# A change to a kernel

A Trainium2 kernel in raw Bass. Each change is traced through the code before it is run; then its result is given, and at the end why.

## The inputs

The reference program's inputs, by name, type and shape:

~~~text
L0_attn_a_hidden_states: float32 [8, 1024, 256]
L0_attn_a_mu_x: float32 [256]
L0_attn_a_W_x1: float32 [160, 256]
L0_attn_a_W_x2: float32 [256, 160]
L0_attn_a_x_bias: float32 [5, 256]
L0_attn_a_W_r: float32 [128, 256]
L0_attn_a_W_k: float32 [128, 256]
L0_attn_a_W_v: float32 [256, 256]
L0_attn_a_W_g: float32 [256, 256]
L0_attn_a_A_w: float32 [64, 256]
L0_attn_a_B_w: float32 [128, 64]
L0_attn_a_b_w: float32 [128]
L0_attn_a_bonus: float32 [4, 32]
L0_attn_a_gn_weight: float32 [256]
L0_attn_a_gn_bias: float32 [256]
L0_attn_a_W_o: float32 [256, 256]
L0_attn_b_Wqkv: float32 [256, 768]
L0_attn_b_bqkv: float32 [768]
L0_attn_b_Wout: float32 [256, 256]
L0_attn_b_bout: float32 [256]
L0_ffn_fast_b: float32 [16, 16]
L0_ffn_w_fc: float32 [1024, 256]
L0_ffn_w_proj: float32 [256, 1024]
L0_ffn_u: float32 [1024, 16]
L0_ffn_v: float32 [16, 256]
L0_ffn_gate: float32 []
~~~

## The kernel

This version passes the check below. Parts that the changes do not touch are left out, as marked.

~~~python
import math
from contextlib import ExitStack
import numpy as np
from concourse import mybir
F32 = mybir.dt.float32
F32R = mybir.dt.float32r
ALU = mybir.AluOpType
ACT = mybir.ActivationFunctionType
AX = mybir.AxisListType
P = 128
BATCH, SEQ, DIM = 8, 1024, 256
KT = DIM // P
TOKENS = BATCH * SEQ
TILES = TOKENS // P
BANK = 512
CHUNK = BANK
CT = CHUNK // P
CHUNKS = TOKENS // CHUNK
EPS = 1e-5
HEADS_A, KD, VD, LOWRANK, GATERANK, MIXES = 4, 128, 256, 32, 64, 5
HK, HV = KD // HEADS_A, VD // HEADS_A
SUB = 32
DIAG = 6
TREE = 7
HIDDEN, RANK = 1024, 16
HT = HIDDEN // P
HEADS, HD, GROUP = 16, 16, 4
GROUPS = HEADS // GROUP
QB = SEQ // P
HALVES = SEQ // BANK
MAIN = 3 * HD
BIASROWS = 4 * QB
SHIFTROW = 96
STACK = SHIFTROW + 2
def round12(a):
    m, e = np.frexp(np.asarray(a, np.float64))
    return np.ldexp(np.rint(m * 4096) / 4096, e).astype(np.float32)
def hi_lo(a):
    hi = round12(a)
    return hi, round12(a - hi)
def slopes():
    start = 2 ** (-2 ** (-(math.log2(HEADS) - 3)))
    return np.asarray([start ** i for i in range(HEADS)], dtype=np.float32)
SLOPE_LO = [h for h in range(HEADS) if hi_lo(slopes()[h])[1] != 0]
# ... lines 45 to 58 left out
    kbias, diag = [], []
# ... lines 60 to 68 left out
    def __init__(self, sem):
        self.sem, self.items, self.count, self.reached = sem, [], 0, {}
    def do(self, issue):
        self.items.append([issue, None, 0])
    def wait(self, *tokens):
        for sem, value in tokens:
            if self.reached.get(sem.name, 0) < value:
                self.reached[sem.name] = value
                self.items.append([None, sem, value])
    def mark(self):
        last = self.items[-1]
        if last[1] is None:
            self.count += 1
            last[1], last[2] = self.sem, 1
            self.marked = (self.sem, self.count)
        return self.marked
    def emit(self, engine):
        for issue, sem, value in self.items:
# ... lines 87 to 94 left out
    def __init__(self, sem):
        self.sem, self.count = sem, 0
    def start(self, queue, out, in_):
        self.count += 16
        queue.items.append([lambda e: e.dma_start(out, in_), self.sem, 16])
        return (self.sem, self.count)
class Slot:
    def __init__(self, buf):
        self.buf, self.read = buf, ()
class Ring:
    def __init__(self, bufs):
        self.slots, self.n = [Slot(b) for b in bufs], 0
    def take(self):
        self.n += 1
        return self.slots[(self.n - 1) % len(self.slots)]
def matmul(pe, out, lhsT, rhs, start=True, stop=True, tile=None):
    if tile is None:
        pe.do(lambda e: e.matmul(out, lhsT, rhs, start=start, stop=stop))
    else:
        pe.do(lambda e: e.matmul(out, lhsT, rhs, start=start, stop=stop, tile_position=tile))
def transpose(pe, out, in_, ident):
    pe.do(lambda e: e.transpose(out, in_, ident))
def activation(act, out, in_, func, bias=0.0, scale=1.0):
    act.do(lambda e: e.activation(out, in_, func, bias=bias, scale=scale))
def copy(q, out, in_):
    q.do(lambda e: e.tensor_copy(out, in_))
def act_copy(act, out, in_):
    act.do(lambda e: e.activation(out, in_, ACT.Copy))
def tensor2(q, out, a, b, op):
    q.do(lambda e: e.tensor_tensor(out, a, b, op))
def scalar2(q, out, in_, s1, s2, op0, op1):
    q.do(lambda e: e.tensor_scalar(out, in_, s1, s2, op0, op1))
def scalar1(q, out, in_, s1, op0):
    q.do(lambda e: e.tensor_scalar(out, in_, s1, None, op0))
def fused(dve, out, in0, scalar, in1, op0, op1):
    dve.do(lambda e: e.scalar_tensor_tensor(out=out, in0=in0, scalar=scalar, in1=in1, op0=op0, op1=op1))
def reduce(dve, out, in_, op, negate=False, absolute=False):
    dve.do(lambda e: e.tensor_reduce(out, in_, axis=AX.X, op=op, negate=negate, apply_absolute_value=absolute))
def memset(q, out, value):
    q.do(lambda e: e.memset(out, value))
def spread(ap, n):
    return ap.unsqueeze(len(ap.shape)).to_broadcast(list(ap.shape) + [n])
def words(ap):
    return ap.bitcast(F32)
def together(*steps):
    steps = [s for s in steps if s is not None]
    while steps:
        for s in list(steps):
            if next(s, steps) is steps:
                steps.remove(s)
class Core:
    def __init__(self, nc, ctx):
        self.nc = nc
        sem = lambda n: ctx.enter_context(nc.semaphore(n))
        self.pe, self.act, self.dve = Queue(sem("pe_done")), Queue(sem("act_done")), Queue(sem("dve_done"))
        self.pool, self.sp = Queue(sem("pool_done")), Queue(sem("sp_done"))
        self.banks = ctx.enter_context(nc.psum_tensor("banks", [P, 8, BANK], F32))
    def run(self):
        with self.nc.Block() as block:
            block.sync(self.sp.emit)
            block.tensor(self.pe.emit)
            block.scalar(self.act.emit)
            block.vector(self.dve.emit)
            block.gpsimd(self.pool.emit)
class Normalizer:
    def __init__(self, core, sb, name, tiles):
        self.core, self.tiles = core, tiles
        self.stats = sb(f"{name}_stats", [P, tiles, 6])
        self.mean_var = sb(f"{name}_mean_var", [P, tiles, 2])
        self.rstd = sb(f"{name}_rstd", [P, tiles])
        self.minus_half = sb(f"{name}_minus_half", [P, tiles])
        memset(core.pool, self.minus_half[:, :], -0.5)
        self.ready = core.pool.mark()
        self.applied = ()
    def statistics(self, x, first, arrived):
        dve, pool = self.core.dve, self.core.pool
        dve.wait(*arrived, *self.applied)
        for i in range(self.tiles):
            dve.do(lambda e, i=i: e.bn_stats(self.stats[:, i, :], x[:, first + i, :]))
        dve.wait(dve.mark())
        for i in range(self.tiles):
            dve.do(lambda e, i=i: e.bn_aggr(self.mean_var[:, i, :], self.stats[:, i, :]))
        pool.wait(self.ready, dve.mark())
        scalar1(pool, self.rstd[:, :], self.mean_var[:, :, 1], EPS, ALU.add)
        pool.wait(pool.mark())
        tensor2(pool, self.rstd[:, :], self.rstd[:, :], self.minus_half[:, :], ALU.pow)
        return pool.mark()
    def scale(self, out, x, first, i):
        scalar2(self.core.dve, out, x[:, first + i, :], self.mean_var[:, i, 0:1], self.rstd[:, i:i + 1],
                ALU.subtract, ALU.mult)
def recurrent_mixer(core, x, x_dram, d):
    nc, pe, act, dve, pool, sp, banks = core.nc, core.pe, core.act, core.dve, core.pool, core.sp, core.banks
    with ExitStack() as ctx:
        sb = lambda n, s, dt=F32: ctx.enter_context(nc.sbuf_tensor("a_" + n, s, dt))
        lane = lambda n: Lane(ctx.enter_context(nc.semaphore("a_" + n)))
        C2 = 2 * SUB
        ident, mask = sb("ident", [P, P]), sb("mask", [P, DIAG * SUB])
        mu_x, x_bias = sb("mu_x", [P, KT]), sb("x_bias", [P, MIXES, KT])
        w_x1 = sb("w_x1", [P, KT, 2 * P])
        w_x2 = sb("w_x2", [P, MIXES, DIM])
        w_r, w_k = sb("w_r", [P, KT, KD]), sb("w_k", [P, KT, KD])
        w_v, w_g, w_o = sb("w_v", [P, KT, VD]), sb("w_g", [P, KT, VD]), sb("w_o", [P, KT, DIM])
        w_a, w_b = sb("w_a", [P, KT, GATERANK]), sb("w_b", [GATERANK, KD])
        b_w, bonus = sb("b_w", [P, 1]), sb("bonus", [P, 1])
        gn_w, gn_b = sb("gn_w", [P, VD]), sb("gn_b", [P, VD])
        xn = Ring([sb(f"xn{i}", [P, DIM]) for i in range(4)])
        xn_t = [sb(f"xn_t{i}", [P, KT, 1 + CHUNK]) for i in range(2)]
        delta = sb("delta", [P, KT, CHUNK])
        z = sb("z", [P, 2, CHUNK])
# ... lines 204 to 211 left out
        k_bonus = sb("k_bonus", [P, CHUNK])
        v = [sb(f"v{i}", [P, CT, VD]) for i in range(2)]
        g_tanh = sb("g_tanh", [P, CT, VD])
        gate = [sb(f"gate{i}", [P, CT, VD]) for i in range(2)]
        masked = sb("masked", [P, HEADS_A, DIAG * SUB])
        diag = sb("diag", [P, HEADS_A, SUB])
        pair = Ring([sb(f"pair{i}", [P, HEADS_A, P]) for i in range(2)])
        k_tok = Ring([sb(f"k_tok{i}", [P, P]) for i in range(2)])
        state = [sb(f"state{i}", [P, VD]) for i in range(2)]
        o = sb("o", [P, CT, VD])
        o_sq = sb("o_sq", [P, CT, VD])
        o_t = sb("o_t", [P, KT, CHUNK])
        sums, rstd, half = sb("sums", [P, CT * HEADS_A]), sb("rstd", [P, CT * HEADS_A]), sb("half", [P, CT * HEADS_A])
        weights, x_lanes = lane("weights"), [lane(f"x{c}") for c in range(CHUNKS)]
        for w in (w_x1, w_x2):
            memset(pool, w[:], 0.0)
        sp.wait(pool.mark())
        tiled = lambda ap: ap.rearrange("(k p) n -> p k n", p=P)
        column = lambda ap: ap.rearrange("(p a) -> p a", a=1)
        x_view = x_dram.rearrange("b (t p) c -> p (b t) c", p=P)
        x_here = []
        def load_x(c):
            x_here.append(x_lanes[c].start(sp, x[:, c * CT:(c + 1) * CT, :], x_view[:, c * CT:(c + 1) * CT, :]))
        load_x(0)
        weights.start(sp, ident[:, :], d["c_ident"])
        weights.start(sp, mu_x[:, :], d["mu_x"])
# ... lines 238 to 247 left out
        weights.start(sp, mask[:, :], d["c_mask"])
        weights.start(sp, gn_w[:, :], d["gn_weight"].partition_broadcast(P))
        loaded = weights.start(sp, gn_b[:, :], d["gn_bias"].partition_broadcast(P))
        for c in range(1, CHUNKS):
            load_x(c)
        for s in pair.slots:
            memset(pool, s.buf[:], 0.0)
        for s in state:
# ... lines 256 to 258 left out
        norm = Normalizer(core, sb, "norm", CT)
        for e in (pe, act, dve, pool):
            e.wait(loaded, zeroed)
        bank = lambda i: banks[:, i, :]
        front, back = Ring([bank(0), bank(1)]), Ring([bank(2), bank(3)])
        products = Slot(banks[:, 4:8, :])
        done = {}
        got = lambda what, c: done.get((what, c), ())
        def prepare(c):
            par, first = c % 2, c * CT
            xt, q0, k0, dec = xn_t[par], q[par], k[par], decay[par]
            rstd_done = norm.statistics(x, first, [x_here[c]])
            dve.wait(rstd_done)
            slots = []
            for i in range(CT):
                s = xn.take()
                dve.wait(*s.read)
                norm.scale(s.buf[:, :], x, first, i)
                slots.append((s, dve.mark()))
            norm.applied = (dve.mark(),)
            yield
# ... lines 280 to 329 left out
            def project(w, s, mixed, rows=P):
                b = front.take()
                pe.wait(mixed, *b.read)
                for kt in range(KT):
                    matmul(pe, b.buf[0:rows, :], w[:, kt, :], s.buf[:, kt, :], kt == 0, kt == KT - 1)
                s.read = (pe.mark(),)
                return b, pe.mark()
# ... lines 337 to 362 left out
            for n, w in ((3, w_v), (4, w_g)):
                s, mixed = mix_in(n)
                yield
                for half_chunk in range(CT // 2):
# ... lines 367 to 380 left out
                    else:
                        act.wait(pe.mark(), *got("gated", c - 1))
                        activation(act, g_tanh[:, two, :], bank2, ACT.Tanh, scale=0.5)
                        dve.wait(act.mark(), *got("out", c - 2))
                        fused(dve, gate[par][:, two, :], g_tanh[:, two, :], 1.0, bank2, ALU.add, ALU.mult)
                        b.read = (dve.mark(),)
                if n == 3:
                    done["v", c] = (act.mark(),)
                    yield
            done["mus", c] = (pe.mark(),)
            done["gated", c] = (dve.mark(),)
            done["mixed", c] = (pool.mark(), dve.mark())
        def recur(c):
            par, first = c % 2, c * CT
            qs, ks = [q[par]] + q_up[1:], [k[par]] + k_up[1:]
            dec = decay[par]
            offset = [0]
# ... lines 398 to 422 left out
                yield
            levelled = [stepped, key, kept, ready[0]]
            pe.wait(*levelled, *got("v", c))
            for i in range(CT):
                tok = i * P
                first_of_sequence = (c * CT + i) % QB == 0
                now, then = (c * CT + i) % 2, (c * CT + i + 1) % 2
                pe.wait(*products.read)
                for part in range(DIAG):
                    kk, qq = (k_bonus, qs[0]) if part == 0 else (ks[part - 1], qs[part - 1])
# ... lines 433 to 450 left out
                b = back.take()
                pe.wait(*b.read)
                transpose(pe, b.buf[:, 0:P], ks[TREE][:, tok:tok + P], ident[:, :])
                kt_slot = k_tok.take()
                act.wait(pe.mark(), *kt_slot.read)
                act_copy(act, kt_slot.buf[:, :], b.buf[:, 0:P])
                k_turned = act.mark()
                b.read = (k_turned,)
                s = pair.take()
                dve.wait(multiplied, *got("summed", 0))
                tensor2(dve, masked[:, :, :], products.buf[:, :, 0:off],
                        mask[:, :].unsqueeze(1).to_broadcast([P, HEADS_A, off]), ALU.mult)
                dve.wait(dve.mark(), *got("placed", 0))
                reduce(dve, diag[:, :, :], masked[:, :, :].rearrange("p h (l t) -> p h t l", l=DIAG), ALU.add)
                summed = dve.mark()
                done["summed", 0] = (summed,)
                act.wait(multiplied, summed, *s.read)
                act_copy(act, s.buf[0:SUB, :, SUB:C2], products.buf[0:SUB, :, off:off + SUB])
                act_copy(act, s.buf[C2:C2 + SUB, :, C2 + SUB:P], products.buf[C2:C2 + SUB, :, off:off + SUB])
                act_copy(act, s.buf[0:C2, :, C2:P], products.buf[0:C2, :, off + SUB:off + SUB + C2])
                products.read = (summed, act.mark())
                for j in range(P // SUB):
                    act_copy(act, s.buf[j * SUB:(j + 1) * SUB, :, j * SUB:(j + 1) * SUB],
                             diag[j * SUB:(j + 1) * SUB, :, :])
                placed = act.mark()
                done["placed", 0] = (placed,)
                yield
                b = back.take()
                pe.wait(*b.read, *got("state", 0))
                if not first_of_sequence:
                    matmul(pe, b.buf[:, 0:VD], qs[TREE][:, tok:tok + P], state[now][:, :], True, False)
                pe.wait(placed)
                for h in range(HEADS_A):
                    matmul(pe, b.buf[:, h * HV:(h + 1) * HV], s.buf[:, h, :], v[par][:, i, h * HV:(h + 1) * HV],
                           first_of_sequence, first_of_sequence or h == HEADS_A - 1)
                s.read = (pe.mark(),)
                act.wait(pe.mark(), *got("o_read", c - 1))
                act_copy(act, o[:, i, :], b.buf[:, 0:VD])
                o_read_out = act.mark()
                b.read = (o_read_out,)
                b = back.take()
                pe.wait(k_turned, *b.read)
                for h in range(HEADS_A):
                    r = h * HK
                    matmul(pe, b.buf[r:r + HK, 0:HV], kt_slot.buf[:, r:r + HK], v[par][:, i, h * HV:(h + 1) * HV],
                           tile=(0, r))
                kt_slot.read = (pe.mark(),)
                dve.wait(pe.mark())
                for h in range(HEADS_A):
                    r, cols = h * HK, slice(h * HV, (h + 1) * HV)
                    if first_of_sequence:
                        copy(dve, state[then][r:r + HK, cols], b.buf[r:r + HK, 0:HV])
                    else:
                        fused(dve, state[then][r:r + HK, cols], state[now][r:r + HK, cols],
                              totals[TREE][r:r + HK, i:i + 1], b.buf[r:r + HK, 0:HV], ALU.mult, ALU.add)
                b.read = (dve.mark(),)
                done["state", 0] = (dve.mark(),)
                dve.wait(dve.mark())
                yield
            done["recurred", c] = (pe.mark(), dve.mark(), act.mark())
            groups = lambda ap: ap.rearrange("p t (h n) -> p (t h) n", n=HV)
            dve.wait(o_read_out)
            reduce(dve, sums[:, :], groups(o[:, :, :]), ALU.add)
            dve.wait(dve.mark())
            scalar1(dve, sums[:, :], sums[:, :], 1.0 / HV, ALU.mult)
# ... lines 516 to 534 left out
            pool.wait(pool.mark())
            tensor2(pool, o[:, :, :], o[:, :, :], wide(gn_b[:, :]), ALU.add)
            dve.wait(pool.mark())
            fused(dve, o[:, :, :], o[:, :, :], 0.5, gate[par][:, :, :], ALU.mult, ALU.mult)
            out_ready = dve.mark()
            yield
            pe.wait(out_ready)
# ... lines 542 to 551 left out
            for i in range(CT):
                b = back.take()
                pe.wait(turned, *b.read)
                for kt in range(KT):
                    matmul(pe, b.buf[:, 0:DIM], o_t[:, kt, i * P:(i + 1) * P], w_o[:, kt, :], kt == 0, kt == KT - 1)
                dve.wait(pe.mark())
                tensor2(dve, x[:, first + i, :], x[:, first + i, :], b.buf[:, 0:DIM], ALU.add)
                b.read = (dve.mark(),)
                if i % 2:
                    yield
            done["projected", c] = (pe.mark(),)
            done["out", c] = (dve.mark(),)
        together(prepare(0))
        for c in range(CHUNKS):
            together(prepare(c + 1) if c + 1 < CHUNKS else None, recur(c))
        core.run()
def feed_forward(core, x, d, tag, out_dram=None):
    nc, pe, act, dve, pool, sp, banks = core.nc, core.pe, core.act, core.dve, core.pool, core.sp, core.banks
    with ExitStack() as ctx:
        sb = lambda n, s, dt=F32: ctx.enter_context(nc.sbuf_tensor(f"{tag}_{n}", s, dt))
        lane = lambda n: Lane(ctx.enter_context(nc.semaphore(f"{tag}_{n}")))
        COPIES = 3
        ROWS = COPIES * SUB
# ... lines 575 to 578 left out
        gate = sb("gate", [P, 1])
# ... lines 580 to 587 left out
        u3_t = sb("u3_t", [ROWS, HIDDEN], F32R)
        low_in = sb("low_in", [P, KT, ROWS])
        low_hi, low_lo = sb("low_hi", [P, KT, ROWS], F32R), sb("low_lo", [P, KT, ROWS], F32R)
        xn = Ring([sb(f"xn{i}", [P, DIM]) for i in range(4)])
        x_hi = Ring([sb(f"x_hi{i}", [P, KT, CHUNK], F32R) for i in range(1)])
        x_lo = sb("x_lo", [P, KT, CHUNK], F32R)
        low = sb("low", [ROWS, CHUNK], F32R)
        relu = Ring([sb(f"relu{i}", [P, CHUNK]) for i in range(2)])
        square = Ring([sb(f"square{i}", [P, CHUNK]) for i in range(2)])
# ... lines 597 to 600 left out
        front, back = Ring([bank(i) for i in range(5)]), Ring([bank(i) for i in range(5, 8)])
        norm = Normalizer(core, sb, "norm", CT)
        weights = lane("weights")
# ... lines 604 to 680 left out
        dve.wait(act.mark())
        done = {}
        got = lambda what, c: done.get((what, c), ())
        stored = [lane(f"out{i}") for i in range(2)] if out_dram is not None else []
        out_view = out_dram.rearrange("b (t p) c -> p (b t) c", p=P) if out_dram is not None else None
        def up(c):
            par, first = c % 2, c * CT
            rstd_done = norm.statistics(x, first, ())
            dve.wait(rstd_done)
            slots = []
            for i in range(CT):
                s = xn.take()
                dve.wait(*s.read)
                norm.scale(s.buf[:, :], x, first, i)
                slots.append((s, dve.mark()))
            norm.applied = (dve.mark(),)
            yield
# ... lines 698 to 743 left out
            xh.read = (pe.mark(),)
            done["up", c] = (dve.mark(),)
        def down(c):
            par, first = c % 2, c * CT
            pe.wait(*got("up", c))
            for i in range(CT):
                b = back.take()
                pe.wait(*b.read)
                for m in range(HT):
                    for r in (r_hi, r_lo):
                        matmul(pe, b.buf[:, 0:DIM], r[par][:, m, i * P:(i + 1) * P], proj_t[:, m, :],
                               m == 0 and r is r_hi, m == HT - 1 and r is r_lo)
                    if m == HT // 2:
                        yield
                s = scaled_out.take()
                dve.wait(pe.mark(), *s.read)
                tensor2(dve, s.buf[:, :], b.buf[:, 0:DIM], scale_row[:, :], ALU.mult)
                b.read = (dve.mark(),)
                pool.wait(dve.mark())
                tensor2(pool, x[:, first + i, :], x[:, first + i, :], s.buf[:, :], ALU.add)
                s.read = (pool.mark(),)
                yield
            done["down", c] = (pe.mark(),)
            if out_dram is not None:
                sp.wait(pool.mark())
                stored[c % 2].start(sp, out_view[:, first:first + CT, :], x[:, first:first + CT, :])
        together(up(0))
        for c in range(CHUNKS):
            together(up(c + 1) if c + 1 < CHUNKS else None, down(c))
        for s in stored:
            sp.wait((s.sem, s.count))
        core.run()
def attention(core, x, d):
    nc, pe, act, dve, pool, sp, banks = core.nc, core.pe, core.act, core.dve, core.pool, core.sp, core.banks
    with ExitStack() as ctx:
        sb = lambda n, s, dt=F32: ctx.enter_context(nc.sbuf_tensor("b_" + n, s, dt))
        lane = lambda n: Lane(ctx.enter_context(nc.semaphore("b_" + n)))
        GW = GROUP * HD
        VW = HD + 1
        SLOT = P // GROUP
# ... lines 784 to 788 left out
        b_v, b_out = sb("b_v", [P, DIM]), sb("b_out", [P, DIM])
        q_stack = sb("q_stack", [STACK, 2 * GROUP, SEQ], F32R)
        k_stack = sb("k_stack", [STACK, 2 * GROUP, SEQ], F32R)
        xn = Ring([sb(f"xn{i}", [P, DIM]) for i in range(2)])
        xn_t = sb("xn_t", [P, KT, SEQ])
        qk = Ring([sb("qk", [P, BANK])])
        qk_hi, qk_lo = sb("qk_hi", [P, SEQ], F32R), sb("qk_lo", [P, SEQ], F32R)
# ... lines 796 to 804 left out
        shift_dram = [nc.dram_tensor(f"b_shift_dram{i}", (2, GROUP, SEQ), F32R, kind="Internal").ap() for i in range(2)]
# ... lines 806 to 808 left out
        norm = Normalizer(core, sb, "norm", QB)
        weights, tables_lane = lane("weights"), lane("tables")
# ... lines 811 to 818 left out
        k_bias = nc.dram_tensor("b_k_bias", (HEADS, BIASROWS, SEQ), F32R, kind="Internal").ap()
# ... lines 820 to 844 left out
        done = {}
        got = lambda what, g: done.get((what, g), ())
        stack_lane = [lane(f"stack{i}") for i in range(2)]
        shift_out, shift_in = lane("shift_out"), lane("shift_in")
        def table(h):
            at = h + sum(other < h for other in SLOPE_LO)
            return [tables[:, at + i, :] for i in range(1 + (h in SLOPE_LO))]
        def add_block_bias(out, h):
            parts = table(h)
            for n, t in enumerate(parts):
                matmul(pe, out, ident_r[:, :], t, False, n == len(parts) - 1)
        def front(g):
            b, hg, slot0 = g // GROUPS, g % GROUPS, g % 2 * GROUP
            if hg == 0:
                rstd_done = norm.statistics(x, b * QB, ())
                dve.wait(rstd_done)
                for i in range(0, QB, 2):
                    m = misc.take()
                    pe.wait(*m.read)
                    for j in range(2):
                        s = xn.take()
                        dve.wait(*s.read)
                        norm.scale(s.buf[:, :], x, b * QB, i + j)
                        pe.wait(dve.mark())
                        for kt in range(KT):
                            at = (kt * 2 + j) * P
# ... lines 871 to 942 left out
            out = shift_out.start(sp, words(shift_dram[g % 2].rearrange("a h (b n) -> (a h b) n", n=P)), words(shift[:, :]))
            done["shift_out", g] = (out,)
            sp.wait(out)
            done["shift_in", g] = (shift_in.start(sp, words(q_stack[SHIFTROW:STACK, slot0:slot0 + GROUP, :]), words(shift_dram[g % 2])),)
        def back(g):
            b, hg, slot0 = g // GROUPS, g % GROUPS, g % 2 * GROUP
            if hg == 0:
# ... lines 950 to 1020 left out
            if hg == GROUPS - 1:
                pe.wait(dve.mark())
                for i in range(QB):
# ... lines 1024 to 1033 left out
                    for kt in range(KT):
                        matmul(pe, m.buf[:, 0:DIM], att_t[:, kt, :], w_out[:, kt, :], kt == 0, kt == KT - 1)
                    done["att_t_read", 0] = (pe.mark(),)
                    tile = x[:, b * QB + i, :]
                    dve.wait(pe.mark())
                    tensor2(dve, tile, tile, m.buf[:, 0:DIM], ALU.add)
                    m.read = (dve.mark(),)
                    pool.wait(dve.mark())
                    tensor2(pool, tile, tile, b_out[:, :], ALU.add)
                    yield
        n = BATCH * GROUPS
        together(front(0))
        for g in range(n):
            if g % GROUPS == 0:
                done["xn_read", g // GROUPS] = ()
            together(front(g + 1) if g + 1 < n else None, back(g))
            done["xn_read", g // GROUPS] = got("projected", g // GROUPS) + got("v_made", g // GROUPS)
        core.run()
def build(nc, d, out):
    with ExitStack() as ctx:
        core = Core(nc, ctx)
        x = ctx.enter_context(nc.sbuf_tensor("x", [P, TILES, DIM], F32))
        recurrent_mixer(core, x, d["hidden_states"], d)
        feed_forward(core, x, d, "ffn1")
        attention(core, x, d)
        feed_forward(core, x, d, "ffn2", out)
BY_PARTITION = ("mu_x", "x_bias")
TRANSPOSED = ("W_x1", "W_x2", "W_r", "W_k", "W_v", "W_g", "A_w", "B_w", "W_o", "fast_b")
def lay_out(name, a):
    a = np.asarray(a)
    if name in TRANSPOSED:
        a = a.T
    if name in BY_PARTITION:
        a = np.moveaxis(a.reshape(a.shape[:-1] + (-1, P)), -1, 0)
    return np.ascontiguousarray(a.reshape(1, 1) if a.ndim == 0 else a)
def kernel(**inputs):
# ... lines 1070 to 1073 left out
    for name, a in list(inputs.items()) + list(constants().items()):
# ... lines 1075 to 1077 left out
        d[short] = nc.dram_tensor(short, a.shape, mybir.dt.from_np(a.dtype), kind="ExternalInput").ap()
    out = nc.dram_tensor("out", (BATCH, SEQ, DIM), F32, kind="ExternalOutput").ap()
# ... lines 1080 to 1082 left out
~~~

## The check

Each version is built for the chip and then run in the instruction-level simulator with its race detector on. The run must end, and the outputs must be finite and agree with the reference within bounds. A version can fail by a data race, a semaphore race, a deadlock, NaN or inf, wrong values, a read of memory that it has not written, or a refusal by the build. The simulator fills memory that was never written with NaN and refuses most reads of bytes that still belong to an earlier tile.

## Change 1, to the kernel above

~~~diff
--- before.py
+++ after.py
@@ -134,14 +134,21 @@
     q.do(lambda e: e.memset(out, value))
 def spread(ap, n):
     return ap.unsqueeze(len(ap.shape)).to_broadcast(list(ap.shape) + [n])
+def token_tiles(dram):
+    return dram.rearrange("b (t p) c -> p (b t) c", p=P)
 def words(ap):
     return ap.bitcast(F32)
-def together(*steps):
-    steps = [s for s in steps if s is not None]
-    while steps:
-        for s in list(steps):
-            if next(s, steps) is steps:
-                steps.remove(s)
+class Pipeline:
+    def __init__(self):
+        self.steps = {}
+    def together(self, *stages):
+        running = [[name, gen, 0] for name, gen in (s for s in stages if s is not None)]
+        while running:
+            stage = min(running, key=lambda r: (r[2] + 0.5) / self.steps.get(r[0], 8))
+            if next(stage[1], running) is running:
+                self.steps[stage[0]] = max(stage[2], 1)
+                running.remove(stage)
+            stage[2] += 1
 class Core:
     def __init__(self, nc, ctx):
         self.nc = nc
@@ -166,11 +173,11 @@
         memset(core.pool, self.minus_half[:, :], -0.5)
         self.ready = core.pool.mark()
         self.applied = ()
-    def statistics(self, x, first, arrived):
+    def statistics(self, x, arrived):
         dve, pool = self.core.dve, self.core.pool
         dve.wait(*arrived, *self.applied)
         for i in range(self.tiles):
-            dve.do(lambda e, i=i: e.bn_stats(self.stats[:, i, :], x[:, first + i, :]))
+            dve.do(lambda e, i=i: e.bn_stats(self.stats[:, i, :], x[:, i, :]))
         dve.wait(dve.mark())
         for i in range(self.tiles):
             dve.do(lambda e, i=i: e.bn_aggr(self.mean_var[:, i, :], self.stats[:, i, :]))
@@ -179,15 +186,16 @@
         pool.wait(pool.mark())
         tensor2(pool, self.rstd[:, :], self.rstd[:, :], self.minus_half[:, :], ALU.pow)
         return pool.mark()
-    def scale(self, out, x, first, i):
-        scalar2(self.core.dve, out, x[:, first + i, :], self.mean_var[:, i, 0:1], self.rstd[:, i:i + 1],
+    def scale(self, out, x, i):
+        scalar2(self.core.dve, out, x[:, i, :], self.mean_var[:, i, 0:1], self.rstd[:, i:i + 1],
                 ALU.subtract, ALU.mult)
-def recurrent_mixer(core, x, x_dram, d):
+def recurrent_mixer(core, x_in, x_out, d):
     nc, pe, act, dve, pool, sp, banks = core.nc, core.pe, core.act, core.dve, core.pool, core.sp, core.banks
     with ExitStack() as ctx:
         sb = lambda n, s, dt=F32: ctx.enter_context(nc.sbuf_tensor("a_" + n, s, dt))
         lane = lambda n: Lane(ctx.enter_context(nc.semaphore("a_" + n)))
         C2 = 2 * SUB
+        X_BUFS = 5
         ident, mask = sb("ident", [P, P]), sb("mask", [P, DIAG * SUB])
         mu_x, x_bias = sb("mu_x", [P, KT]), sb("x_bias", [P, MIXES, KT])
         w_x1 = sb("w_x1", [P, KT, 2 * P])
@@ -197,6 +205,7 @@
         w_a, w_b = sb("w_a", [P, KT, GATERANK]), sb("w_b", [GATERANK, KD])
         b_w, bonus = sb("b_w", [P, 1]), sb("bonus", [P, 1])
         gn_w, gn_b = sb("gn_w", [P, VD]), sb("gn_b", [P, VD])
+        xs = [sb(f"x{i}", [P, CT, DIM]) for i in range(X_BUFS)]
         xn = Ring([sb(f"xn{i}", [P, DIM]) for i in range(4)])
         xn_t = [sb(f"xn_t{i}", [P, KT, 1 + CHUNK]) for i in range(2)]
         delta = sb("delta", [P, KT, CHUNK])
@@ -212,26 +221,30 @@
         k_bonus = sb("k_bonus", [P, CHUNK])
         v = [sb(f"v{i}", [P, CT, VD]) for i in range(2)]
         g_tanh = sb("g_tanh", [P, CT, VD])
-        gate = [sb(f"gate{i}", [P, CT, VD]) for i in range(2)]
+        gate = [sb(f"gate{i}", [P, CT, VD]) for i in range(3)]
         masked = sb("masked", [P, HEADS_A, DIAG * SUB])
         diag = sb("diag", [P, HEADS_A, SUB])
         pair = Ring([sb(f"pair{i}", [P, HEADS_A, P]) for i in range(2)])
         k_tok = Ring([sb(f"k_tok{i}", [P, P]) for i in range(2)])
         state = [sb(f"state{i}", [P, VD]) for i in range(2)]
-        o = sb("o", [P, CT, VD])
+        o_bufs = [sb(f"o{i}", [P, CT, VD]) for i in range(2)]
         o_sq = sb("o_sq", [P, CT, VD])
         o_t = sb("o_t", [P, KT, CHUNK])
         sums, rstd, half = sb("sums", [P, CT * HEADS_A]), sb("rstd", [P, CT * HEADS_A]), sb("half", [P, CT * HEADS_A])
-        weights, x_lanes = lane("weights"), [lane(f"x{c}") for c in range(CHUNKS)]
+        weights = lane("weights")
+        loads, stores = [lane(f"load{i}") for i in range(X_BUFS)], [lane(f"store{i}") for i in range(X_BUFS)]
         for w in (w_x1, w_x2):
             memset(pool, w[:], 0.0)
         sp.wait(pool.mark())
         tiled = lambda ap: ap.rearrange("(k p) n -> p k n", p=P)
         column = lambda ap: ap.rearrange("(p a) -> p a", a=1)
-        x_view = x_dram.rearrange("b (t p) c -> p (b t) c", p=P)
-        x_here = []
+        done = {}
+        got = lambda what, c: done.get((what, c), ())
         def load_x(c):
-            x_here.append(x_lanes[c].start(sp, x[:, c * CT:(c + 1) * CT, :], x_view[:, c * CT:(c + 1) * CT, :]))
+            if c < CHUNKS:
+                sp.wait(*got("stored", c - X_BUFS))
+                done["x", c] = (loads[c % X_BUFS].start(sp, xs[c % X_BUFS][:, :, :],
+                                                        token_tiles(x_in)[:, c * CT:(c + 1) * CT, :]),)
         load_x(0)
         weights.start(sp, ident[:, :], d["c_ident"])
         weights.start(sp, mu_x[:, :], d["mu_x"])
@@ -248,8 +261,7 @@
         weights.start(sp, mask[:, :], d["c_mask"])
         weights.start(sp, gn_w[:, :], d["gn_weight"].partition_broadcast(P))
         loaded = weights.start(sp, gn_b[:, :], d["gn_bias"].partition_broadcast(P))
-        for c in range(1, CHUNKS):
-            load_x(c)
+        load_x(1)
         for s in pair.slots:
             memset(pool, s.buf[:], 0.0)
         for s in state:
@@ -262,18 +274,17 @@
         bank = lambda i: banks[:, i, :]
         front, back = Ring([bank(0), bank(1)]), Ring([bank(2), bank(3)])
         products = Slot(banks[:, 4:8, :])
-        done = {}
-        got = lambda what, c: done.get((what, c), ())
         def prepare(c):
-            par, first = c % 2, c * CT
+            par, x = c % 2, xs[c % X_BUFS]
             xt, q0, k0, dec = xn_t[par], q[par], k[par], decay[par]
-            rstd_done = norm.statistics(x, first, [x_here[c]])
+            load_x(c + 2)
+            rstd_done = norm.statistics(x, got("x", c))
             dve.wait(rstd_done)
             slots = []
             for i in range(CT):
                 s = xn.take()
                 dve.wait(*s.read)
-                norm.scale(s.buf[:, :], x, first, i)
+                norm.scale(s.buf[:, :], x, i)
                 slots.append((s, dve.mark()))
             norm.applied = (dve.mark(),)
             yield
@@ -381,8 +392,8 @@
                     else:
                         act.wait(pe.mark(), *got("gated", c - 1))
                         activation(act, g_tanh[:, two, :], bank2, ACT.Tanh, scale=0.5)
-                        dve.wait(act.mark(), *got("out", c - 2))
-                        fused(dve, gate[par][:, two, :], g_tanh[:, two, :], 1.0, bank2, ALU.add, ALU.mult)
+                        dve.wait(act.mark(), *got("gate_read", c - 3))
+                        fused(dve, gate[c % 3][:, two, :], g_tanh[:, two, :], 1.0, bank2, ALU.add, ALU.mult)
                         b.read = (dve.mark(),)
                 if n == 3:
                     done["v", c] = (act.mark(),)
@@ -391,7 +402,7 @@
             done["gated", c] = (dve.mark(),)
             done["mixed", c] = (pool.mark(), dve.mark())
         def recur(c):
-            par, first = c % 2, c * CT
+            par, o = c % 2, o_bufs[c % 2]
             qs, ks = [q[par]] + q_up[1:], [k[par]] + k_up[1:]
             dec = decay[par]
             offset = [0]
@@ -423,10 +434,8 @@
                 yield
             levelled = [stepped, key, kept, ready[0]]
             pe.wait(*levelled, *got("v", c))
-            for i in range(CT):
+            def pair_products(i):
                 tok = i * P
-                first_of_sequence = (c * CT + i) % QB == 0
-                now, then = (c * CT + i) % 2, (c * CT + i + 1) % 2
                 pe.wait(*products.read)
                 for part in range(DIAG):
                     kk, qq = (k_bonus, qs[0]) if part == 0 else (ks[part - 1], qs[part - 1])
@@ -451,65 +460,77 @@
                 b = back.take()
                 pe.wait(*b.read)
                 transpose(pe, b.buf[:, 0:P], ks[TREE][:, tok:tok + P], ident[:, :])
-                kt_slot = k_tok.take()
-                act.wait(pe.mark(), *kt_slot.read)
-                act_copy(act, kt_slot.buf[:, :], b.buf[:, 0:P])
-                k_turned = act.mark()
-                b.read = (k_turned,)
-                s = pair.take()
+                turned, keys, s = pe.mark(), k_tok.take(), pair.take()
                 dve.wait(multiplied, *got("summed", 0))
                 tensor2(dve, masked[:, :, :], products.buf[:, :, 0:off],
                         mask[:, :].unsqueeze(1).to_broadcast([P, HEADS_A, off]), ALU.mult)
-                dve.wait(dve.mark(), *got("placed", 0))
-                reduce(dve, diag[:, :, :], masked[:, :, :].rearrange("p h (l t) -> p h t l", l=DIAG), ALU.add)
-                summed = dve.mark()
-                done["summed", 0] = (summed,)
-                act.wait(multiplied, summed, *s.read)
+                act.wait(multiplied, dve.mark(), *s.read)
                 act_copy(act, s.buf[0:SUB, :, SUB:C2], products.buf[0:SUB, :, off:off + SUB])
                 act_copy(act, s.buf[C2:C2 + SUB, :, C2 + SUB:P], products.buf[C2:C2 + SUB, :, off:off + SUB])
                 act_copy(act, s.buf[0:C2, :, C2:P], products.buf[0:C2, :, off + SUB:off + SUB + C2])
-                products.read = (summed, act.mark())
+                products.read = (dve.mark(), act.mark())
+                act.wait(turned, *keys.read)
+                act_copy(act, keys.buf[:, :], b.buf[:, 0:P])
+                b.read = (act.mark(),)
+                k_turned = act.mark()
+                dve.wait(dve.mark(), *got("placed", 0))
+                reduce(dve, diag[:, :, :], masked[:, :, :].rearrange("p h (l t) -> p h t l", l=DIAG), ALU.add)
+                done["summed", 0] = (dve.mark(),)
+                act.wait(dve.mark())
                 for j in range(P // SUB):
                     act_copy(act, s.buf[j * SUB:(j + 1) * SUB, :, j * SUB:(j + 1) * SUB],
                              diag[j * SUB:(j + 1) * SUB, :, :])
-                placed = act.mark()
-                done["placed", 0] = (placed,)
-                yield
+                done["placed", 0] = (act.mark(),)
+                return keys, k_turned, s, act.mark()
+            def advance(i, keys, k_turned, s, placed):
+                tok = i * P
+                first_of_sequence = (c * CT + i) % QB == 0
+                now, then = (c * CT + i) % 2, (c * CT + i + 1) % 2
+                b = back.take()
+                pe.wait(k_turned, *b.read)
+                for h in range(HEADS_A):
+                    r = h * HK
+                    matmul(pe, b.buf[r:r + HK, 0:HV], keys.buf[:, r:r + HK], v[par][:, i, h * HV:(h + 1) * HV],
+                           tile=(0, r))
+                keys.read = (pe.mark(),)
+                kv_done, kv = pe.mark(), b
                 b = back.take()
                 pe.wait(*b.read, *got("state", 0))
                 if not first_of_sequence:
                     matmul(pe, b.buf[:, 0:VD], qs[TREE][:, tok:tok + P], state[now][:, :], True, False)
+                dve.wait(kv_done, *got("state_read", 0), *got("state", 0))
+                for h in range(HEADS_A):
+                    r, cols = h * HK, slice(h * HV, (h + 1) * HV)
+                    if first_of_sequence:
+                        copy(dve, state[then][r:r + HK, cols], kv.buf[r:r + HK, 0:HV])
+                    else:
+                        fused(dve, state[then][r:r + HK, cols], state[now][r:r + HK, cols],
+                              totals[TREE][r:r + HK, i:i + 1], kv.buf[r:r + HK, 0:HV], ALU.mult, ALU.add)
+                kv.read = (dve.mark(),)
+                done["state", 0] = (dve.mark(),)
                 pe.wait(placed)
                 for h in range(HEADS_A):
                     matmul(pe, b.buf[:, h * HV:(h + 1) * HV], s.buf[:, h, :], v[par][:, i, h * HV:(h + 1) * HV],
                            first_of_sequence, first_of_sequence or h == HEADS_A - 1)
-                s.read = (pe.mark(),)
-                act.wait(pe.mark(), *got("o_read", c - 1))
+                s.read = done["state_read", 0] = (pe.mark(),)
+                act.wait(pe.mark(), *got("o_read", c - 2))
                 act_copy(act, o[:, i, :], b.buf[:, 0:VD])
-                o_read_out = act.mark()
-                b.read = (o_read_out,)
-                b = back.take()
-                pe.wait(k_turned, *b.read)
-                for h in range(HEADS_A):
-                    r = h * HK
-                    matmul(pe, b.buf[r:r + HK, 0:HV], kt_slot.buf[:, r:r + HK], v[par][:, i, h * HV:(h + 1) * HV],
-                           tile=(0, r))
-                kt_slot.read = (pe.mark(),)
-                dve.wait(pe.mark())
-                for h in range(HEADS_A):
-                    r, cols = h * HK, slice(h * HV, (h + 1) * HV)
-                    if first_of_sequence:
-                        copy(dve, state[then][r:r + HK, cols], b.buf[r:r + HK, 0:HV])
-                    else:
-                        fused(dve, state[then][r:r + HK, cols], state[now][r:r + HK, cols],
-                              totals[TREE][r:r + HK, i:i + 1], b.buf[r:r + HK, 0:HV], ALU.mult, ALU.add)
-                b.read = (dve.mark(),)
-                done["state", 0] = (dve.mark(),)
-                dve.wait(dve.mark())
+                b.read = (act.mark(),)
+            ahead = pair_products(0)
+            yield
+            for i in range(CT):
+                current = ahead
+                if i + 1 < CT:
+                    ahead = pair_products(i + 1)
+                    yield
+                advance(i, *current)
                 yield
+            done["o", c] = (act.mark(),)
             done["recurred", c] = (pe.mark(), dve.mark(), act.mark())
+        def finish(c):
+            o, x = o_bufs[c % 2], xs[c % X_BUFS]
             groups = lambda ap: ap.rearrange("p t (h n) -> p (t h) n", n=HV)
-            dve.wait(o_read_out)
+            dve.wait(*got("o", c), *got("rstd_read", c - 1))
             reduce(dve, sums[:, :], groups(o[:, :, :]), ALU.add)
             dve.wait(dve.mark())
             scalar1(dve, sums[:, :], sums[:, :], 1.0 / HV, ALU.mult)
@@ -535,7 +556,8 @@
             pool.wait(pool.mark())
             tensor2(pool, o[:, :, :], o[:, :, :], wide(gn_b[:, :]), ALU.add)
             dve.wait(pool.mark())
-            fused(dve, o[:, :, :], o[:, :, :], 0.5, gate[par][:, :, :], ALU.mult, ALU.mult)
+            fused(dve, o[:, :, :], o[:, :, :], 0.5, gate[c % 3][:, :, :], ALU.mult, ALU.mult)
+            done["gate_read", c] = (dve.mark(),)
             out_ready = dve.mark()
             yield
             pe.wait(out_ready)
@@ -555,17 +577,22 @@
                 for kt in range(KT):
                     matmul(pe, b.buf[:, 0:DIM], o_t[:, kt, i * P:(i + 1) * P], w_o[:, kt, :], kt == 0, kt == KT - 1)
                 dve.wait(pe.mark())
-                tensor2(dve, x[:, first + i, :], x[:, first + i, :], b.buf[:, 0:DIM], ALU.add)
+                tensor2(dve, x[:, i, :], x[:, i, :], b.buf[:, 0:DIM], ALU.add)
                 b.read = (dve.mark(),)
                 if i % 2:
                     yield
             done["projected", c] = (pe.mark(),)
-            done["out", c] = (dve.mark(),)
-        together(prepare(0))
-        for c in range(CHUNKS):
-            together(prepare(c + 1) if c + 1 < CHUNKS else None, recur(c))
+            sp.wait(dve.mark())
+            done["stored", c] = (stores[c % X_BUFS].start(sp, token_tiles(x_out)[:, c * CT:(c + 1) * CT, :], x[:, :, :]),)
+        pipeline = Pipeline()
+        for c in range(-1, CHUNKS + 1):
+            pipeline.together(("recur", recur(c)) if 0 <= c < CHUNKS else None,
+                              ("finish", finish(c - 1)) if c > 0 else None,
+                              ("prepare", prepare(c + 1)) if c + 1 < CHUNKS else None)
+        for s in stores:
+            sp.wait((s.sem, s.count))
         core.run()
-def feed_forward(core, x, d, tag, out_dram=None):
+def feed_forward(core, x_in, x_out, d, tag):
     nc, pe, act, dve, pool, sp, banks = core.nc, core.pe, core.act, core.dve, core.pool, core.sp, core.banks
     with ExitStack() as ctx:
         sb = lambda n, s, dt=F32: ctx.enter_context(nc.sbuf_tensor(f"{tag}_{n}", s, dt))
@@ -588,9 +615,11 @@
         u3_t = sb("u3_t", [ROWS, HIDDEN], F32R)
         low_in = sb("low_in", [P, KT, ROWS])
         low_hi, low_lo = sb("low_hi", [P, KT, ROWS], F32R), sb("low_lo", [P, KT, ROWS], F32R)
+        X_BUFS = 4
+        xs = [sb(f"x{i}", [P, CT, DIM]) for i in range(X_BUFS)]
         xn = Ring([sb(f"xn{i}", [P, DIM]) for i in range(4)])
-        x_hi = Ring([sb(f"x_hi{i}", [P, KT, CHUNK], F32R) for i in range(1)])
-        x_lo = sb("x_lo", [P, KT, CHUNK], F32R)
+        x_hi = Ring([sb(f"x_hi{i}", [P, KT, CHUNK], F32R) for i in range(2)])
+        x_lo_bufs = [sb(f"x_lo{i}", [P, KT, CHUNK], F32R) for i in range(2)]
         low = sb("low", [ROWS, CHUNK], F32R)
         relu = Ring([sb(f"relu{i}", [P, CHUNK]) for i in range(2)])
         square = Ring([sb(f"square{i}", [P, CHUNK]) for i in range(2)])
@@ -681,17 +710,22 @@
         dve.wait(act.mark())
         done = {}
         got = lambda what, c: done.get((what, c), ())
-        stored = [lane(f"out{i}") for i in range(2)] if out_dram is not None else []
-        out_view = out_dram.rearrange("b (t p) c -> p (b t) c", p=P) if out_dram is not None else None
+        loads, stores = [lane(f"load{i}") for i in range(X_BUFS)], [lane(f"store{i}") for i in range(X_BUFS)]
+        def load_x(c):
+            if c < CHUNKS:
+                sp.wait(*got("stored", c - X_BUFS))
+                done["x", c] = (loads[c % X_BUFS].start(sp, xs[c % X_BUFS][:, :, :],
+                                                        token_tiles(x_in)[:, c * CT:(c + 1) * CT, :]),)
         def up(c):
-            par, first = c % 2, c * CT
-            rstd_done = norm.statistics(x, first, ())
+            par, x, x_lo = c % 2, xs[c % X_BUFS], x_lo_bufs[c % 2]
+            load_x(c + 2)
+            rstd_done = norm.statistics(x, got("x", c))
             dve.wait(rstd_done)
             slots = []
             for i in range(CT):
                 s = xn.take()
                 dve.wait(*s.read)
-                norm.scale(s.buf[:, :], x, first, i)
+                norm.scale(s.buf[:, :], x, i)
                 slots.append((s, dve.mark()))
             norm.applied = (dve.mark(),)
             yield
@@ -744,7 +778,7 @@
             xh.read = (pe.mark(),)
             done["up", c] = (dve.mark(),)
         def down(c):
-            par, first = c % 2, c * CT
+            par, x = c % 2, xs[c % X_BUFS]
             pe.wait(*got("up", c))
             for i in range(CT):
                 b = back.take()
@@ -760,20 +794,21 @@
                 tensor2(dve, s.buf[:, :], b.buf[:, 0:DIM], scale_row[:, :], ALU.mult)
                 b.read = (dve.mark(),)
                 pool.wait(dve.mark())
-                tensor2(pool, x[:, first + i, :], x[:, first + i, :], s.buf[:, :], ALU.add)
+                tensor2(pool, x[:, i, :], x[:, i, :], s.buf[:, :], ALU.add)
                 s.read = (pool.mark(),)
                 yield
             done["down", c] = (pe.mark(),)
-            if out_dram is not None:
-                sp.wait(pool.mark())
-                stored[c % 2].start(sp, out_view[:, first:first + CT, :], x[:, first:first + CT, :])
-        together(up(0))
-        for c in range(CHUNKS):
-            together(up(c + 1) if c + 1 < CHUNKS else None, down(c))
-        for s in stored:
+            sp.wait(pool.mark())
+            done["stored", c] = (stores[c % X_BUFS].start(sp, token_tiles(x_out)[:, c * CT:(c + 1) * CT, :], x[:, :, :]),)
+        load_x(0)
+        load_x(1)
+        pipeline = Pipeline()
+        for c in range(-1, CHUNKS):
+            pipeline.together(("down", down(c)) if c >= 0 else None, ("up", up(c + 1)) if c + 1 < CHUNKS else None)
+        for s in stores:
             sp.wait((s.sem, s.count))
         core.run()
-def attention(core, x, d):
+def attention(core, x_in, x_out, d):
     nc, pe, act, dve, pool, sp, banks = core.nc, core.pe, core.act, core.dve, core.pool, core.sp, core.banks
     with ExitStack() as ctx:
         sb = lambda n, s, dt=F32: ctx.enter_context(nc.sbuf_tensor("b_" + n, s, dt))
@@ -789,6 +824,8 @@
         b_v, b_out = sb("b_v", [P, DIM]), sb("b_out", [P, DIM])
         q_stack = sb("q_stack", [STACK, 2 * GROUP, SEQ], F32R)
         k_stack = sb("k_stack", [STACK, 2 * GROUP, SEQ], F32R)
+        X_BUFS = 3
+        xs = [sb(f"x{i}", [P, QB, DIM]) for i in range(X_BUFS)]
         xn = Ring([sb(f"xn{i}", [P, DIM]) for i in range(2)])
         xn_t = sb("xn_t", [P, KT, SEQ])
         qk = Ring([sb("qk", [P, BANK])])
@@ -845,7 +882,13 @@
         done = {}
         got = lambda what, g: done.get((what, g), ())
         stack_lane = [lane(f"stack{i}") for i in range(2)]
-        shift_out, shift_in = lane("shift_out"), lane("shift_in")
+        shift_out, shift_in = lane("shift_out"), [lane(f"shift_in{i}") for i in range(2)]
+        loads, stores = [lane(f"load{i}") for i in range(X_BUFS)], [lane(f"store{i}") for i in range(X_BUFS)]
+        def load_x(b):
+            if b < BATCH:
+                sp.wait(*got("stored", b - X_BUFS))
+                done["x", b] = (loads[b % X_BUFS].start(sp, xs[b % X_BUFS][:, :, :],
+                                                        token_tiles(x_in)[:, b * QB:(b + 1) * QB, :]),)
         def table(h):
             at = h + sum(other < h for other in SLOPE_LO)
             return [tables[:, at + i, :] for i in range(1 + (h in SLOPE_LO))]
@@ -856,7 +899,9 @@
         def front(g):
             b, hg, slot0 = g // GROUPS, g % GROUPS, g % 2 * GROUP
             if hg == 0:
-                rstd_done = norm.statistics(x, b * QB, ())
+                x = xs[b % X_BUFS]
+                load_x(b + 1)
+                rstd_done = norm.statistics(x, got("x", b))
                 dve.wait(rstd_done)
                 for i in range(0, QB, 2):
                     m = misc.take()
@@ -864,7 +909,7 @@
                     for j in range(2):
                         s = xn.take()
                         dve.wait(*s.read)
-                        norm.scale(s.buf[:, :], x, b * QB, i + j)
+                        norm.scale(s.buf[:, :], x, i + j)
                         pe.wait(dve.mark())
                         for kt in range(KT):
                             at = (kt * 2 + j) * P
@@ -943,7 +988,7 @@
             out = shift_out.start(sp, words(shift_dram[g % 2].rearrange("a h (b n) -> (a h b) n", n=P)), words(shift[:, :]))
             done["shift_out", g] = (out,)
             sp.wait(out)
-            done["shift_in", g] = (shift_in.start(sp, words(q_stack[SHIFTROW:STACK, slot0:slot0 + GROUP, :]), words(shift_dram[g % 2])),)
+            done["shift_in", g] = (shift_in[g % 2].start(sp, words(q_stack[SHIFTROW:STACK, slot0:slot0 + GROUP, :]), words(shift_dram[g % 2])),)
         def back(g):
             b, hg, slot0 = g // GROUPS, g % GROUPS, g % 2 * GROUP
             if hg == 0:
@@ -1034,29 +1079,34 @@
                     for kt in range(KT):
                         matmul(pe, m.buf[:, 0:DIM], att_t[:, kt, :], w_out[:, kt, :], kt == 0, kt == KT - 1)
                     done["att_t_read", 0] = (pe.mark(),)
-                    tile = x[:, b * QB + i, :]
+                    tile = xs[b % X_BUFS][:, i, :]
                     dve.wait(pe.mark())
                     tensor2(dve, tile, tile, m.buf[:, 0:DIM], ALU.add)
                     m.read = (dve.mark(),)
                     pool.wait(dve.mark())
                     tensor2(pool, tile, tile, b_out[:, :], ALU.add)
                     yield
+                sp.wait(pool.mark())
+                done["stored", b] = (stores[b % X_BUFS].start(sp, token_tiles(x_out)[:, b * QB:(b + 1) * QB, :],
+                                                              xs[b % X_BUFS][:, :, :]),)
+        load_x(0)
         n = BATCH * GROUPS
-        together(front(0))
-        for g in range(n):
-            if g % GROUPS == 0:
-                done["xn_read", g // GROUPS] = ()
-            together(front(g + 1) if g + 1 < n else None, back(g))
-            done["xn_read", g // GROUPS] = got("projected", g // GROUPS) + got("v_made", g // GROUPS)
+        pipeline = Pipeline()
+        for g in range(-1, n):
+            pipeline.together(("back", back(g)) if g >= 0 else None, ("front", front(g + 1)) if g + 1 < n else None)
+            b = g // GROUPS
+            done["xn_read", b] = got("projected", b) + got("v_made", b)
+        for s in stores:
+            sp.wait((s.sem, s.count))
         core.run()
 def build(nc, d, out):
     with ExitStack() as ctx:
         core = Core(nc, ctx)
-        x = ctx.enter_context(nc.sbuf_tensor("x", [P, TILES, DIM], F32))
-        recurrent_mixer(core, x, d["hidden_states"], d)
-        feed_forward(core, x, d, "ffn1")
-        attention(core, x, d)
-        feed_forward(core, x, d, "ffn2", out)
+        between = [nc.dram_tensor(f"x{i}", (BATCH, SEQ, DIM), F32, kind="Internal").ap() for i in range(3)]
+        recurrent_mixer(core, d["hidden_states"], between[0], d)
+        feed_forward(core, between[0], between[1], d, "ffn1")
+        attention(core, between[1], between[2], d)
+        feed_forward(core, between[2], out, d, "ffn2")
 BY_PARTITION = ("mu_x", "x_bias")
 TRANSPOSED = ("W_x1", "W_x2", "W_r", "W_k", "W_v", "W_g", "A_w", "B_w", "W_o", "fast_b")
 def lay_out(name, a):
~~~

### Trace

1. Hunks in order.
- `token_tiles` added; `together` becomes `Pipeline`, with stages stepped by remembered step counts.
- `statistics` and `scale` lose `first`.
- Mixer: `xs` (5 buffers), 3 `gate`, 2 `o`, `loads`/`stores` lanes; `done` moved up; `load_x` waits `stored`.
- `recur` is split into `pair_products`, `advance` and a new generator `finish`.
- `feed_forward`: 4 `xs`, 2 `x_hi`, 2 `x_lo`, loads and stores.
- `attention`: 3 `xs`, two `shift_in` lanes, loads and stores, changed `xn_read` loop.
- `build`: three Internal DRAM tensors replace the SBUF `x`.

2. Space. The old `x` took 64 tiles × 1 KiB = 64 KiB per partition. The mixer adds 20 KiB of `xs`, 4 of `gate` and 4 of `o`; `feed_forward` adds 16 + 4 + 4; `attention` adds 24. Every phase shrinks. The new lanes number ten at most per phase, where the mixer drops sixteen.

3. `Pipeline.together`. With all counts 0 the key is 0.5/8 for unknown names, and `min` takes the first. A finished stage leaves `running`. Every token names an instruction already queued, so whatever interleaving results, the wait graph points backwards and has no cycle. One thing that can break is a `got` asked before its `done`; that is tested below.

4. Mixer loads. Iteration -1 runs `prepare(0)`, which calls `load_x(2)`; chunks 0 and 1 were issued earlier. Iteration c runs `prepare(c+1)`, which loads c+3 and waits `stored` for c-2. That was set by `finish(c-2)` in iteration c-1. At c=2, load 5 reuses `xs[0]` after store 0. At c=12 the last load, 15, waits `stored` 10. The store waits `dve.mark()` after the last x add, and DVE is the only engine that reads or writes x, so the overwrite is ordered.

5. Lane counts. Can two DMAs be in flight on one lane? `loads[0]` serves 0, 5, 10, 15: load 5 follows store 0, which follows DVE work that waited load 0. `stores[0]` serves 0, 5, 10, 15: store 5 follows load 5, which waited store 0. The Trainium skill's DMA page warns about two in-flight DMAs sharing a semaphore; neither lane does that. The tail waits on every store lane, so the next phase reads finished DRAM.

6. `pair_products`. DVE multiplies `products` into `masked`. ACT then runs `act.wait(multiplied, dve.mark(), *s.read)` and only then reads the same banks, so DVE and ACT do not share a bank at once, which the Trainium skill's PSUM page calls a collision. `products.read = (dve.mark(), act.mark())` covers both readers before PE writes again. `masked` is rewritten after `got("summed", 0)`, `diag` after `got("placed", 0)`, and the diagonal copies wait the reduce.

7. Two-deep rings with look-ahead. Chunk takes: i=0 slot 0, i=1 slot 1, then `advance(0)` sets slot 0's `read`, then i=2 takes slot 0. The next chunk's i=0 takes slot 0 after `advance(2)` set it. `keys` follows the same order. The `back` ring has two banks; `advance` holds both `kv` and `b`, with no yield until both have `read` set, so no other generator takes a bank in between in the printed lines.

8. State. DVE writes `state[then]` earlier than before. Could PE still read that buffer? Its last reader is the previous `advance`'s matmul, covered by `state_read`; `dve.wait(kv_done, *got("state_read", 0), *got("state", 0))` waits it and also the previous state write, replacing the removed `dve.wait(dve.mark())`. PE's next read waits `got("state", 0)`. `totals` reaches DVE through `kv_done`, behind `pe.wait(*levelled, ...)`.

9. `finish`. `o_bufs[c % 2]` is written by `recur(c)` after `got("o_read", c - 2)`; `finish(c-2)` ran in iteration c-1, so a key set there exists. `gate[(c+1)%3]` is overwritten after `gate_read` of c-2, set in iteration c-1. `rstd_read` is set in no printed line. If it is empty, does DVE overwrite `sums` too early? The previous `finish` made DVE wait the pool mark after the `gn_b` add, which follows the earlier pool work, so printed pool readers are covered. Reuse of `q_up` and `k_up` sits in lines left out; `recurred` is still published with PE, DVE and ACT marks.

10. Stale marks. `mark()` after a trailing wait returns `self.marked`. `done["o", c]` follows a yield, yet the `o` copy was already marked for `b.read`, so the token is at least that. The mixer's `sp.wait(dve.mark())` and the `feed_forward` `sp.wait(pool.mark())` likewise follow marked work. In `attention` the last pool add of `tile` is unmarked when it yields. Front may append pool work; a later instruction marked on the same pool queue covers it, the Trainium skill calling that queue strict FIFO. Only a front step that ended on a bare pool wait would give an older mark. The printed pool waits are each followed by an instruction, though front is partly left out.

11. `feed_forward`. `up(c)` loads c+2 into `xs[(c+2)%4]`, waiting `stored` c-2. It runs in iteration c-1, and `down(c-2)` ran in c-2. Load 4 thus follows store 0. `x_lo_bufs[c % 2]` alternates with the `x_hi` ring, so `xh.read` from c-2 describes both. Pool reads x after a DVE mark, and DVE waited the load.

12. `attention`. `load_x(b+1)` into `xs[(b+1)%3]` waits `stored` b-2; b=2 loads batch 3 into `xs[0]` after store 0, and batch 7 follows store 4. `xn_read` for b-1 is set after iteration 4b-2, before the front that rewrites `xn_t` at iteration 4b-1, the same point as the removed loop. At g=-1 it writes an empty key -1. The split `shift_in` lanes keep two groups' increments apart.

13. Forecast. No printed access is left unordered. The riskiest new one is the early write of `state[then]`, closed by the `state_read` wait. Residual risk lies in the omitted parts of `recur`, `prepare`, `front` and `back`, now interleaved differently. A pass is expected; a data race would be the likeliest failure.

Verdict before the run: it passes the check (chance of passing: 77 in 100).

### Result

The version passed the check.

## Why change 1 passed

A near version failed with a semaphore race:

~~~text
SemaphoreRace: SP (I-19253) increments semaphore 130:b_shift_in from 16 to 32 and is not ordered after PE (I-20787)'s wait for it >= 16, which can be met by SP (I-19219) (incremented it to 16) and also by this update: on hardware the wait may pass after either.
~~~

From that version to this one:

~~~diff
--- before.py
+++ after.py
@@ -883,5 +883,5 @@
         got = lambda what, g: done.get((what, g), ())
         stack_lane = [lane(f"stack{i}") for i in range(2)]
-        shift_out, shift_in = lane("shift_out"), lane("shift_in")
+        shift_out, shift_in = lane("shift_out"), [lane(f"shift_in{i}") for i in range(2)]
         loads, stores = [lane(f"load{i}") for i in range(X_BUFS)], [lane(f"store{i}") for i in range(X_BUFS)]
         def load_x(b):
@@ -989,5 +989,5 @@
             done["shift_out", g] = (out,)
             sp.wait(out)
-            done["shift_in", g] = (shift_in.start(sp, words(q_stack[SHIFTROW:STACK, slot0:slot0 + GROUP, :]), words(shift_dram[g % 2])),)
+            done["shift_in", g] = (shift_in[g % 2].start(sp, words(q_stack[SHIFTROW:STACK, slot0:slot0 + GROUP, :]), words(shift_dram[g % 2])),)
         def back(g):
             b, hg, slot0 = g // GROUPS, g % GROUPS, g % 2 * GROUP
~~~

The place where the near version broke is the lane for `shift_in`. In the printed lines of `front`, SP waits only for `out` before it starts that DMA; no printed line makes SP wait for PE to have consumed the previous group's shift. `front(g + 1)` and `back(g)` are interleaved, so two groups' increments can be outstanding together.

`shift_in[g % 2].start(...)` with the list of two lanes keeps them apart. The near version had one lane. By `self.count += 16`, values 16 and 32 are groups 0 and 1. The message says PE's wait for >= 16 can be met by SP (I-19219) and also by SP (I-19253), which raises 16 to 32 unordered after the wait. The rule is the message's, save that an increment ordered after the counted one is also safe, and no printed line makes SP wait for that one; the Trainium skill's DMA page agrees, since two DMAs in flight on one semaphore let a wait pass before the first has landed.

With two lanes, a lane's next increment is for group g + 2, whose `front` is issued in the iteration after `back(g)` is complete. The shift's chain back to PE is in lines left out, so that ordering is likely, and the passing run supports it.

The passing kernel also had one lane. Likely its strict alternation in `together` put PE's wait ahead of the work feeding the next shift; `Pipeline` changed that interleaving.

On a chip. No chip run of this version is shown, and a pass in the simulator leaves that open.

The trace in hindsight. Step 12 touches the deciding place, "The split `shift_in` lanes keep two groups' increments apart", but does not say why one lane fails under `Pipeline`, nor trace reuse by group g + 2. Step 13 ranks the early `state[then]` write as riskiest; the run that failed did so on `b_shift_in`. Steps 5, 7, 8, 11 and 12 recount correctly. Steps 9 and 10 leaned on left-out lines (`rstd_read`, `front`); the pass settles them for the checker only. The unseen `q_up` and `k_up` reuse is settled likewise.

To carry over. When a change alters how two generators interleave, check each DMA semaphore they share: if the queue can start the next group's DMA both before the consumer's wait for the previous count and before the previous group's DMA has completed, each in-flight group needs its own lane, or the queue needs a wait that puts the next DMA behind one of the two.
